# A change to a kernel

A Trainium2 kernel in raw Bass. Each change is traced through the code before it is run; then its result is given, and at the end why.

## The inputs

From the reference program:

~~~python
kernel_name = 'mk_cond_seq_d2_seqx_r4_7568c9'
~~~

The reference program's inputs, by name, type and shape:

~~~text
x: float32 [128, 64, 256]
cond_1024: float32 [128, 256]
L0_cond_mat_qkv_w: float32 [768, 256]
L0_cond_q_bias: float32 [256]
L0_cond_v_bias: float32 [256]
L0_cond_scale_mul: float32 [1, 16, 1, 1]
L0_cond_proj_w: float32 [256, 256]
L0_cond_proj_b: float32 [256]
L0_cond_ada_w: float32 [1536, 256]
L0_cond_ada_b: float32 [1536]
L0_cond_fc1_w: float32 [1024, 256]
L0_cond_fc1_b: float32 [1024]
L0_cond_fc2_w: float32 [256, 1024]
L0_cond_fc2_b: float32 [256]
L1_cond_norm_g: float32 [256]
L1_cond_norm_b: float32 [256]
L1_cond_Wq: float32 [256, 256]
L1_cond_bq: float32 [256]
L1_cond_Wk: float32 [256, 256]
L1_cond_bk: float32 [256]
L1_cond_Wv: float32 [256, 256]
L1_cond_bv: float32 [256]
L1_cond_emb_W: float32 [256, 512]
L1_cond_emb_b: float32 [512]
L1_cond_sn_g: float32 [256]
L1_cond_sn_b: float32 [256]
L1_cond_out_W: float32 [256, 256]
L1_cond_out_b: float32 [256]
~~~

## The kernel

This version passes the check below. Parts that the changes do not touch are left out, as marked.

~~~python
import math
from contextlib import ExitStack
import numpy as np
import concourse.bass as bass
from concourse import mybir
ALU = mybir.AluOpType
ACT = mybir.ActivationFunctionType
F32 = mybir.dt.float32
BF16 = mybir.dt.bfloat16
X_AXIS = mybir.AxisListType.X
P = 128
B, L, C = 128, 64, 256
H = 16
HD = C // H
D_FF = 1024
NC_ = C // P
SEQ = P // L
TILES = B // SEQ
UNROLL = 4
GROUPS = TILES // UNROLL
HPC = P // HD
G_ = HPC // 2
HI, LO = 0, 1
SPLITS = ((HI, HI), (HI, LO), (LO, HI))
# ... lines 25 to 28 left out
class Tile:
# ... lines 30 to 32 left out
    def slot(self, slots):
        return self.u % slots
    def since(self, slots, each=1):
        if isinstance(self.n, int) and self.n < slots:
            return None
        return (self.n + 1 - slots) * each
    def rows(self, x):
        return x[:, bass.ds(self.j, 1), self.u]
def pipeline(eng, stages, tiles=TILES, unroll=UNROLL, reach=4):
    deepest = max(lag for lag, _ in stages)
    ahead = min(lag for lag, _ in stages)
    first = -(-(deepest + reach) // unroll)
    last = tiles // unroll + ahead // unroll
    def step(j, u, known):
        for lag, stage in stages:
            if known and not 0 <= unroll * j + u - lag < tiles:
                continue
            stage(Tile(j, u - lag, unroll))
    for s in range(unroll * (ahead // unroll), unroll * first):
        step(0, s, True)
    with eng.Fori(first, last) as j:
        for u in range(unroll):
            step(j, u, False)
    for s in range(unroll * last, tiles + deepest):
        step(0, s, True)
# ... lines 58 to 68 left out
class Shared:
    def __init__(self, nc, ctx):
        def sb(name, shape, dt):
            return ctx.enter_context(nc.sbuf_tensor(name, shape, dt))
# ... lines 73 to 91 left out
        self.b_fc2 = sb("b_fc2", [P, C], F32)
# ... lines 93 to 104 left out
def setup(nc, m, x, cond, qkv_w, q_bias, v_bias, scale_mul, proj_w, proj_b, ada_w, ada_b,
          fc1_w, fc1_b, fc2_w, fc2_b, norm_g, norm_b, wq, bq, wk, bk, wv, bv,
          emb_w, emb_b, sn_g, sn_b, out_w, out_b):
    with ExitStack() as ctx:
        def sb(name, shape, dt=F32):
            return ctx.enter_context(nc.sbuf_tensor(name, shape, dt))
        def sem(name):
            return ctx.enter_context(nc.semaphore(name))
# ... lines 113 to 134 left out
        ps = [ctx.enter_context(nc.psum_tensor(f"set_ps{i}", [P, 512], F32)) for i in range(6)]
# ... lines 136 to 158 left out
        def row(a):
            return a[None, :].to_broadcast([P, a.shape[0]])
# ... lines 161 to 166 left out
        def _(sp):
            load(sp, [(cond_sb[:], cond)], cond_here)
            load(sp, [(w_ada[:], ada_w.rearrange(CHUNKED, p=P))], ada_here)
            load(sp, [(m.x_all[:, X_PARTS[0]:X_PARTS[1]], x_tiles(x)[:, X_PARTS[0]:X_PARTS[1]])], m.x_here[0])
            load(sp, [(qkv_full[:], qkv_w.rearrange(CHUNKED, p=P))], qkv_here)
            load(sp, [(w_emb[:], emb_w.rearrange(CHUNKED, p=P))], emb_here)
            load(sp, [(m.w_proj[:], proj_w.rearrange(CHUNKED, p=P))], attention_here)
            sp.wait_ge(gammas_made, 1)
            sp.dma_start(m.gammas, gamma_rows[:]).then_inc(gammas_stored, 16)
            sp.wait_ge(gammas_stored, 16)
            part = slice(X_PARTS[1], X_PARTS[2])
            load(sp, [(m.x_all[:, part], x_tiles(x)[:, part])], m.x_here[1])
            sp.wait_ge(attention_here, 16 * 2)
        @block.scalar
        def _(act):
            load(act, [(head_scale[:], scale_mul.rearrange("a h b c -> (a b c) h").to_broadcast([P, H]))], heads_here)
# ... lines 183 to 189 left out
            load(act, [(m.b_fc1[:], column(fc1_b)), (m.b_fc2[:], row(fc2_b))], m.ff_here)
# ... lines 191 to 197 left out
            act.activation(m.w_qkv[:, HI], qkv_full[:], ACT.Copy).then_inc(qkv_hi_made, 1)
        @block.gpsimd
        def _(pool):
# ... lines 201 to 211 left out
            pool.affine_select(out=band[:].rearrange("p (h e) -> p h e", e=HD),
                               in_=m.same_head[:].rearrange("p (h e) -> p h e", e=HD), compare_op=ALU.is_ge, fill=0.0,
                               base=0, pattern=[[-HD, HPC], [0, HD]], channel_multiplier=1).then_inc(consts_made, 1)
            pool.wait_ge(consts_made, 10)
            pool.affine_select(out=m.same_head[:].rearrange("p (h e) -> p h e", e=HD),
                               in_=band[:].rearrange("p (h e) -> p h e", e=HD), compare_op=ALU.is_ge, fill=0.0,
                               base=HD - 1, pattern=[[HD, HPC], [0, HD]], channel_multiplier=-1).then_inc(consts_made, 1)
# ... lines 219 to 223 left out
            pool.tensor_tensor(m.w_qkv[:, LO], qkv_full[:], m.w_qkv[:, HI], ALU.subtract)
# ... lines 225 to 255 left out
        def _(dve):
# ... lines 257 to 262 left out
            dve.tensor_scalar(top[:], top[:], -80.0, 0.0, ALU.add, ALU.max).then_inc(heads_made, 1)
            dve.wait_ge(heads_made, 3)
            dve.tensor_scalar(m.minus_shift[:], top[:], -1.0, None, ALU.mult)
# ... lines 266 to 278 left out
            dve.tensor_tensor(gamma_rows[:], ps[1][:], b_ada_row[:], ALU.add).then_inc(gammas_made, 1)
            dve.wait_ge(products, 2)
            for k, (to, one) in enumerate(((m.scale1, 1.0), (m.scale2, 1.0), (m.shift1, 0.0), (m.shift2, 0.0))):
                for c in range(NC_):
                    i = k * NC_ + c
                    dve.tensor_scalar(to[:, c, :], ps[2 + i // 4][:, (i % 4) * B:(i % 4 + 1) * B],
                                      b_ada[:, 2 * NC_ + i:2 * NC_ + i + 1], one, ALU.add, ALU.add)
            dve.wait_ge(emb_here, 16 * 4)
            dve.tensor_scalar(b_sn_half[:], b_sn[:], 0.5, None, ALU.mult).then_inc(b_halved, 1)
            dve.wait_ge(products, 3)
            for c in range(NC_):
                dve.tensor_scalar(scale_plus[:, c, :], ps[4][:, c * B:(c + 1) * B], b_emb[:, c:c + 1], 1.0,
                                  ALU.add, ALU.add).then_inc(modulations, 1)
                dve.tensor_scalar(m.shift3[:, c, :], ps[4][:, (NC_ + c) * B:(NC_ + c + 1) * B],
                                  b_emb[:, NC_ + c:NC_ + c + 1], 0.5, ALU.add, ALU.mult).then_inc(modulations, 1)
            dve.wait_ge(modulations, 4)
            dve.wait_ge(b_halved, 1)
            for c in range(NC_):
                dve.tensor_scalar(m.scale3[:, c, :], scale_plus[:, c, :], g_sn[:, c:c + 1], 0.5, ALU.mult, ALU.mult)
                dve.scalar_tensor_tensor(m.shift3[:, c, :], scale_plus[:, c, :], b_sn_half[:, c:c + 1], m.shift3[:, c, :],
                                         ALU.mult, ALU.add)
def x_tiles(x):
    return x.rearrange("(j u s) l c -> (s l) j u c", s=SEQ, u=UNROLL)
def reuse(eng, sem, tile, slots, each=1):
    count = tile.since(slots, each)
    if count is not None:
        eng.wait_ge(sem, count)
def bank_free(eng, sem, tile, offset, each=1):
    n = tile.n + offset
    if isinstance(n, int):
# ... lines 309 to 312 left out
def attention_pass(nc, m, x, fc1_w):
    PAIRS = H // 2
    VW = HD + 1
    FIRST_OF_PART = [UNROLL * g for g in X_PARTS[:3]]
    with ExitStack() as ctx:
        def sb(name, shape, dt=F32, slots=2):
            return [ctx.enter_context(nc.sbuf_tensor(f"{name}{i}", shape, dt)) for i in range(slots)]
        def sem(name):
            return ctx.enter_context(nc.semaphore(name))
# ... lines 322 to 328 left out
        v_split = sb("v_split", [P, 2, PAIRS, 2, HD], BF16, 4)
        v_pairs = sb("v_pairs", [P, SEQ, 2, 2, PAIRS, VW], BF16, 4)
# ... lines 331 to 336 left out
        k_pairs = sb("k_pairs", [P, 4, 2, NC_, SEQ, G_, 2, L], BF16, 1)[0]
        e_full = sb("e_full", [P, SEQ, PAIRS, L], F32, 1)[0]
        e_split = sb("e_split", [P, 2, SEQ, PAIRS, L], BF16)
# ... lines 340 to 342 left out
        gain = sb("gain", [P, 4, C], F32, 1)[0]
        branch = sb("branch", [P, C])
        ps_x = ctx.enter_context(nc.psum_tensor("ps_x", [P, 512], F32))
        ps_qk = ctx.enter_context(nc.psum_tensor("ps_qk", [P, 512], F32))
        ps_v = ctx.enter_context(nc.psum_tensor("ps_v", [P, 512], F32))
        ps_qkt = ctx.enter_context(nc.psum_tensor("ps_qkt", [P, 512], F32))
        ps_s = ctx.enter_context(nc.psum_tensor("ps_s", [P, SEQ, PAIRS, L], F32))
        ps_o = ctx.enter_context(nc.psum_tensor("ps_o", [P, SEQ, 512], F32))
        o_blocks = ps_o[:, :, 0:PAIRS // 2 * 4 * VW].rearrange(
            "p s (k g r e) -> p s k g r e", k=PAIRS // 2, g=2, r=2)
        ps_xt, ps_ot = ps_x[:, 0:C], ps_x[:, C:2 * C]
        ps_vv, ps_y = ps_v[:, 0:C], ps_v[:, C:2 * C]
        gain_here = [sem(f"gain_here{i}") for i in range(2)]
        k_pairs_here = [sem(f"k_pairs_here{i}") for i in range(2)]
        fc1_hi_made = sem("fc1_hi_made")
        cleared = sem("cleared")
        k_cleared = sem("k_cleared")
        ones_set = sem("ones_set")
        stats_made = sem("stats_made")
        mean_made = sem("mean_made")
        var_eps_made = sem("var_eps_made")
# ... lines 364 to 394 left out
        branch_made = sem("branch_made")
        x_updated = sem("x_updated")
        block = ctx.enter_context(nc.Block())
        gamma1 = m.gammas.rearrange("(j u s) n -> s j u n", s=SEQ, u=UNROLL)
        @block.sync
        def _(sp):
            def load_gain(t):
                if t.u % 2 == 0:
                    return
                if isinstance(t.n, int):
                    reuse(sp, branch_made, t, 4)
                for s in range(SEQ):
                    source = gamma1[s:s + 1, bass.ds(t.j, 1), t.u - 1:t.u + 1, 0:C]
                    sp.dma_start(gain[s * L:(s + 1) * L, t.u - 1:t.u + 1, :],
                                 source.rearrange("s j u n -> (s j) u n").to_broadcast([L, 2, C])
                                 ).then_inc(gain_here[t.u // 2], 16)
            def load_later(t):
                if isinstance(t.n, int) and t.n < GROUPS - X_PARTS[2]:
                    group = slice(X_PARTS[2] + t.n, X_PARTS[2] + t.n + 1)
                    sp.dma_start(m.x_all[:, group], x_tiles(x)[:, group]).then_inc(m.x_here[2], 16)
                if isinstance(t.n, int) and t.n == GROUPS - X_PARTS[2] - 1:
                    sp.dma_start(m.fc1_full[:], fc1_w.rearrange(CHUNKED, p=P)).then_inc(m.ff_here, 16)
            def place_k(t):
# ... lines 418 to 424 stand in the diff
                    for r in range(2):
                        rows = slice((2 * g + r) * HD, (2 * g + r + 1) * HD)
                        sp.dma_start(
                            k_pairs[rows, two, :, :, :, g, r, :].rearrange("p t a c s k -> p (t a c s) k"),
                            qk_t[rows, 1, two].rearrange("p t a c (s k) -> p (t a c s) k", s=SEQ)
                        ).then_inc(k_pairs_here[t.u // 2], 16)
            pipeline(sp, [(9, load_gain), (5, place_k), (0, load_later)])
            sp.wait_ge(x_updated, TILES)
# ... lines 433 to 445 stand in the diff
                pool.wait_ge(mean_made, t.n + 1)
                pool.tensor_tensor(rstd[t.slot(4)][:], mean_var[t.slot(4)][:, 1:2], m.eps_ln[:], ALU.add).then_inc(var_eps_made, 1)
                pool.wait_ge(var_eps_made, t.n + 1)
                pool.tensor_tensor(rstd[t.slot(4)][:], rstd[t.slot(4)][:], m.minus_half[:, 0:1], ALU.pow).then_inc(rstd_made, 1)
            def normalise(t):
                a = t.slot(2)
                pool.wait_ge(factors_made, t.n + 1)
                reuse(pool, qk_turned, t, 2)
                pool.tensor_tensor(heads(qk_hat[a][:]), heads(qk[a][:]), over_channels(factors[a][:]), ALU.mult
                                   ).then_inc(qk_hat_made, 1)
            def x1_low(t):
                a = t.slot(2)
                pool.wait_ge(x1_hi_made, t.n + 1)
                reuse(pool, qkv_done, t, 2)
                pool.tensor_tensor(x1_split[a][:, LO], x1_t[:], x1_split[a][:, HI], ALU.subtract).then_inc(x1_lo_made, 1)
            def add(t):
                a = t.slot(2)
                pool.wait_ge(branch_made, t.n + 1)
                pool.tensor_tensor(t.rows(m.x_all), t.rows(m.x_all), branch[a][:, None, :], ALU.add
                                   ).then_inc(x_updated, 1)
            def split_fc1(t):
                if isinstance(t.n, int) and t.n == TILES - 1:
                    pool.wait_ge(fc1_hi_made, 1)
                    pool.tensor_tensor(m.w_fc1[:, LO], m.fc1_full[:], m.w_fc1[:, HI], ALU.subtract)
            def e_lo(t):
                a = t.slot(2)
                pool.wait_ge(exp_made, t.n + 1)
# ... lines 473 to 479 stand in the diff
                a = t.slot(2)
                act.wait_ge(x1_made, t.n + 1)
                reuse(act, x1_lo_made, t, 1)
                for s in range(SEQ):
                    act.activation(x1_t[:, 1, s * L:(s + 1) * L], ps_xt[:, P + s * L:P + (s + 1) * L], ACT.Identity,
                                   bias=by_seq(m.shift1, 1, t, s), scale=by_seq(m.scale1, 1, t, s)
                                   ).then_inc(x1_second, 1)
            def x1_high(t):
                a = t.slot(2)
                act.wait_ge(x1_second, (t.n + 1) * SEQ)
                reuse(act, qkv_done, t, 2)
                act.activation(x1_split[a][:, HI], x1_t[:], ACT.Copy).then_inc(x1_hi_made, 1)
            def square(t):
                a = t.slot(2)
                act.wait_ge(qk_biased, t.n + 1)
                reuse(act, norms_made, t, 1)
                act.activation(squares[:], qk[a][:], ACT.Square).then_inc(squared, 1)
            def v_hi(t):
                a = t.slot(2)
                act.wait_ge(qkv_done, t.n + 1)
                reuse(act, v_placed, t, 4)
                act.activation(v_split[t.slot(4)][:, HI].rearrange("p k r e -> p (k r e)"), ps_vv, ACT.Copy
# ... lines 502 to 512 left out
            def qk_hi(t):
# ... lines 514 to 516 left out
                act.activation(qk_t[:, :, t.slot(4), HI].rearrange("p w c k -> p w (c k)"),
                               ps_qkt[:, :].rearrange("p (w k) -> p w k", w=2), ACT.Copy).then_inc(qk_hi_made, 1)
            def split_fc1(t):
                if isinstance(t.n, int) and t.n == TILES - 1:
                    act.wait_ge(m.ff_here, 16 * 3)
                    act.activation(m.w_fc1[:, HI], m.fc1_full[:], ACT.Copy).then_inc(fc1_hi_made, 1)
            def high_exponentials(t):
# ... lines 524 to 526 left out
                act.activation(flat(e_split[a][:, HI]), flat(ps_s[:]), ACT.Exp, bias=m.minus_shift[:])
# ... lines 528 to 537 left out
            pipeline(act, [(4, v_hi), (4, square), (2, modulate_second), (8, high_exponentials), (5, qk_hi),
                           (2, x1_high), (8, full_exponentials), (4, logs), (10, o_copy), (5, split_fc1),
                           (4, factor)])
        @block.tensor
        def _(pe):
            def project(t):
                a = t.slot(2)
                pe.wait_ge(o_t_made, t.n + 1)
                reuse(pe, branch_made, t, 1)
                bank_free(pe, v_lo_made, t, 7)
                pe.matmul(ps_y, m.ones[:], m.rows_proj, start=True, stop=False)
                for c in range(NC_):
                    last = pe.matmul(ps_y, o_t[a][:, c, :], m.w_proj[:, c, :], start=False, stop=(c == NC_ - 1))
# ... lines 551 to 559 left out
            def probs_v(t):
# ... lines 561 to 563 left out
                if isinstance(t.n, int) and t.n < 4:
                    pe.wait_ge(ones_set, 8)
                reuse(pe, o_made, t, 1)
                for s in range(SEQ):
                    for k in range(PAIRS // 2):
                        for i, (e, v) in enumerate(SPLITS):
                            last = pe.matmul(
                                o_blocks[:, s, k].rearrange("p g r e -> p (g r e)"),
                                e_split[a][:, e, s, 2 * k:2 * k + 2].rearrange("p k q -> p (k q)"),
                                v_pairs[t.slot(4)][:, s, v, :, 2 * k:2 * k + 2].rearrange("p r k e -> p k r e"),
                                start=(i == 0), stop=(i == 2))
                last.then_inc(pv_done, 1)
            def scores(t):
# ... lines 577 to 579 left out
                for s in range(SEQ):
                    for c in range(NC_):
                        for g in range(G_):
                            for i, (k, q) in enumerate(SPLITS):
                                last = pe.matmul(ps_s[:, s, G_ * c + g],
                                                 k_pairs[:, t.slot(4), k, c, s, g].rearrange("p r k -> p (r k)"),
                                                 qk_t[:, 0, t.slot(4), q, c, s * L:(s + 1) * L], start=(i == 0), stop=(i == 2))
# ... lines 587 to 594 left out
            def qkv(t):
# ... lines 596 to 604 left out
                bank_free(pe, branch_made, t, -8)
# ... lines 606 to 619 left out
            pipeline(pe, [(8, scores), (11, project), (5, turn_qk), (9, probs_v), (10, turn_o), (3, qkv), (1, turn_x)])
        @block.vector
        def _(dve):
            def reduce_norms(t):
# ... lines 624 to 626 left out
                dve.tensor_reduce(norms[a][:], heads(squares[:]), X_AXIS, ALU.add).then_inc(norms_made, 1)
                dve.wait_ge(norms_made, t.n + 1)
                dve.scalar_tensor_tensor(norms[a][:], norms[a][:], 1e-24, m.norm_weight[:], ALU.max, ALU.mult
                                         ).then_inc(norms_weighted, 1)
            def modulate(t):
# ... lines 632 to 634 left out
                for s in range(SEQ):
                    at = slice(s * L, (s + 1) * L)
                    last = dve.tensor_scalar(x1_t[:, 0, at], ps_xt[:, at], by_seq(m.scale1, 0, t, s),
                                             by_seq(m.shift1, 0, t, s), ALU.mult, ALU.add)
                last.then_inc(x1_made, 1)
            def residual(t):
                a = t.slot(2)
                dve.wait_ge(proj_done, t.n + 1)
                reuse(dve, x_updated, t, 2)
                dve.wait_ge(gain_here[t.u // 2], (t.j + 1) * 16 * SEQ)
                dve.tensor_tensor(branch[a][:], ps_y, gain[:, t.slot(4)], ALU.mult).then_inc(branch_made, 1)
            def v_low(t):
# ... lines 647 to 649 left out
                dve.tensor_tensor(v_split[t.slot(4)][:, LO].rearrange("p k r e -> p (k r e)"), ps_vv,
                                  v_split[t.slot(4)][:, HI].rearrange("p k r e -> p (k r e)"), ALU.subtract).then_inc(v_lo_made, 1)
            def place_v(t):
# ... lines 653 to 655 left out
                if isinstance(t.n, int) and t.n < 4:
                    dve.wait_ge(cleared, 4)
                for s in range(SEQ):
                    for r in range(2):
                        last = dve.tensor_copy(v_pairs[t.slot(4)][r * L:(r + 1) * L, s, :, r, :, 0:HD],
                                               v_split[t.slot(4)][s * L:(s + 1) * L, :, :, r, :])
                last.then_inc(v_placed, 1)
            def outputs(t):
                a = t.slot(2)
                dve.wait_ge(pv_done, t.n + 1)
                dve.reciprocal(inv_sum[a][:], o_blocks[:, :, :, 0, :, HD]).then_inc(sums_inverted, 1)
                dve.wait_ge(sums_inverted, t.n + 1)
                reuse(dve, o_turned, t, 1)
                for g in range(2):
                    for s in range(SEQ):
                        to = o_full[s * L:(s + 1) * L, :].rearrange("p (k g r e) -> p k g r e", g=2, r=2, e=HD)[:, :, g]
                        last = dve.tensor_tensor(
                            to, o_blocks[g * L:(g + 1) * L, s, :, g, :, 0:HD],
                            inv_sum[a][g * L:(g + 1) * L, s, :, :, None].to_broadcast([L, PAIRS // 2, 2, HD]), ALU.mult)
                last.then_inc(o_made, 1)
            def statistics(t):
                a = t.slot(2)
                if isinstance(t.n, int) and t.n in FIRST_OF_PART:
                    part = FIRST_OF_PART.index(t.n)
                    dve.wait_ge(m.x_here[part], 16 * (GROUPS - X_PARTS[2] if part == 2 else 1))
                if not isinstance(t.n, int) or t.n:
# ... lines 682 to 684 left out
                dve.bn_stats(stats[a][:], t.rows(m.x_all).rearrange("p j n -> p (j n)")).then_inc(stats_made, 1)
            def aggregate(t):
                a = t.slot(2)
                if isinstance(t.n, int) and t.n == TILES - 1:
                    dve.wait_ge(stats_made, TILES)
                    dve.wait_ge(x_hat_made, TILES - 4)
                dve.bn_aggr(mean_var[t.slot(4)][:], stats[a][:]).then_inc(mean_made, 1)
            def qk_lo(t):
                a = t.slot(2)
                dve.wait_ge(qk_hi_made, t.n + 1)
                dve.tensor_tensor(qk_t[:, :, t.slot(4), LO].rearrange("p w c k -> p w (c k)"),
                                  ps_qkt[:, :].rearrange("p (w k) -> p w k", w=2),
                                  qk_t[:, :, t.slot(4), HI].rearrange("p w c k -> p w (c k)"), ALU.subtract).then_inc(qk_lo_made, 1)
            def hat(t):
                a = t.slot(2)
                dve.wait_ge(rstd_made, t.n + 1)
                reuse(dve, x_hat_t, t, 2)
                dve.tensor_scalar(x_hat[a][:, None, :], t.rows(m.x_all), mean_var[t.slot(4)][:, 0:1], rstd[t.slot(4)][:],
                                  ALU.subtract, ALU.mult).then_inc(x_hat_made, 1)
            def biases(t):
                a = t.slot(2)
# ... lines 706 to 714 stand in the diff
    return a[:, :, None].to_broadcast([a.shape[0], a.shape[1], HD])
def flat(a):
    names = " ".join("abcdef"[:len(a.shape) - 1])
    return a.rearrange(f"p {names} -> p ({names})")
def by_seq(a, c, t, s):
    return a[:, c, :].rearrange("p (j k) -> p j k", k=UNROLL * SEQ)[:, bass.ds(t.j, 1), t.u * SEQ + s]
def feed_forward_pass(nc, m, fc2_w, wq, wk, wv, out_w):
    T = UNROLL
    BLOCKS = TILES // T
    F_CHUNKS = D_FF // P
    N = T * P
    with ExitStack() as ctx:
        def sb(name, shape, dt=F32, slots=2):
            return [ctx.enter_context(nc.sbuf_tensor(f"f_{name}{i}", shape, dt)) for i in range(slots)]
        def sem(name):
            return ctx.enter_context(nc.semaphore(f"f_{name}"))
        fc2_full = sb("fc2_full", [P, F_CHUNKS, C], F32, 1)[0]
        qvk3_full = fc2_full[:].rearrange("p f n -> p (f n)")[:, 0:NC_ * 3 * C].rearrange("p (c n) -> p c n", c=NC_)
        stats = sb("stats", [P, T, 6])
        mean_var = sb("mean_var", [P, T, 2])
        rstd = sb("rstd", [P, T])
        x_hat = sb("x_hat", [P, T, C])
# ... lines 737 to 740 left out
        gain = sb("gain", [P, T, C])
        branch = sb("branch", [P, T, C])
        ps_t = ctx.enter_context(nc.psum_tensor("f_ps_t", [P, NC_, N], F32))
        ps_h = [ctx.enter_context(nc.psum_tensor(f"f_ps_h{i}", [P, N], F32)) for i in range(4)]
        ps_y = ctx.enter_context(nc.psum_tensor("f_ps_y", [P, T, C], F32))
        gain_here = [sem(f"gain_here{i}") for i in range(2)]
        fc2_here = sem("fc2_here")
        qvk3_here = sem("qvk3_here")
        qvk3_hi_made = sem("qvk3_hi_made")
        w_hi_made = sem("w_hi_made")
        w_lo_made = sem("w_lo_made")
        stats_made = sem("stats_made")
        mean_made = sem("mean_made")
        var_eps_made = sem("var_eps_made")
        rstd_made = sem("rstd_made")
        x_hat_made = sem("x_hat_made")
        x_turned = sem("x_turned")
        x_scaled = sem("x_scaled")
        x2_made = sem("x2_made")
        x2_hi_made = sem("x2_hi_made")
        x2_lo_made = sem("x2_lo_made")
        fc1_done = sem("fc1_done")
        h_made = sem("h_made")
        h_lo_even = sem("h_lo_even")
        h_lo_odd = sem("h_lo_odd")
# ... lines 766 to 771 stand in the diff
        def rows(t):
            return m.x_all[:, bass.ds(t.n, 1)].rearrange("p b u n -> p (b u) n")
        def by_block(a, t):
            a = a[:].rearrange("p c (b s) -> p c b s", s=T * SEQ)[:, :, bass.ds(t.n, 1), :]
            return a.rearrange("p c b s -> p c (b s)")[:, :, :, None].to_broadcast([P, NC_, T * SEQ, L])
        def run(eng, stages):
            pipeline(eng, stages, BLOCKS, 2, 2)
        @block.sync
        def _(sp):
            sp.dma_start(fc2_full[:], fc2_w.rearrange(CHUNKED, p=P)).then_inc(fc2_here, 16)
            sp.dma_start(m.w_out3[:], out_w.rearrange(CHUNKED, p=P)).then_inc(m.linear_here, 16)
            sp.wait_ge(w_lo_made, 1)
            for k, source in enumerate((wq, wv, wk)):
                sp.dma_start(qvk3_full[:, :, k * C:(k + 1) * C], source.rearrange(CHUNKED, p=P)).then_inc(qvk3_here, 16)
            sp.wait_ge(m.linear_here, 16 * 4)
        @block.gpsimd
        def _(pool):
            def shift(t):
                pool.wait_ge(x_scaled, t.n + 1)
                pool.tensor_tensor(x2[:].rearrange("p c (s l) -> p c s l", l=L),
                                   x2[:].rearrange("p c (s l) -> p c s l", l=L), by_block(m.shift2, t), ALU.add
                                   ).then_inc(x2_made, 1)
            def rstd_of(t):
                a = t.slot(2)
                reuse(pool, x_hat_made, t, 2, T)
                pool.wait_ge(mean_made, (t.n + 1) * T)
                pool.tensor_tensor(rstd[a][:], mean_var[a][:, :, 1], m.eps_ln[:].to_broadcast([P, T]), ALU.add
                                   ).then_inc(var_eps_made, 1)
# ... lines 800 to 810 stand in the diff
            def split_fc2(t):
                if isinstance(t.n, int) and t.n == 0:
                    pool.wait_ge(w_hi_made, 1)
                    pool.tensor_tensor(m.w_fc2[:, LO], fc2_full[:], m.w_fc2[:, HI], ALU.subtract).then_inc(w_lo_made, 1)
            def split_qvk3(t):
                if isinstance(t.n, int) and t.n == BLOCKS - 1:
                    pool.wait_ge(qvk3_hi_made, 1)
                    pool.tensor_tensor(m.w_qvk3[:, LO], qvk3_full, m.w_qvk3[:, HI], ALU.subtract)
            def h_low_odd(t):
                a = t.slot(2)
                for f in range(1, F_CHUNKS, 2):
                    pool.wait_ge(h_made, t.n * F_CHUNKS + f + 1)
                    pool.tensor_tensor(h_split[a][:, LO, f], h[f % 4][:], h_split[a][:, HI, f], ALU.subtract
                                       ).then_inc(h_lo_odd, 1)
            run(pool, [(2, shift), (2, split_fc2), (0, rstd_of), (5, update), (5, add), (3, h_low_odd),
                       (3, split_qvk3)])
        @block.scalar
        def _(act):
            def load_gain(t):
                a = t.slot(2)
                reuse(act, branch_gained, t, 2)
                for s in range(SEQ):
                    source = gamma2[s:s + 1, bass.ds(t.n, 1), :, C:2 * C].rearrange("s b u n -> (s b) u n")
                    act.dma_start(gain[a][s * L:(s + 1) * L], source.to_broadcast([L, T, C])
                                  ).then_inc(gain_here[a], 16)
            def split_fc2(t):
                if isinstance(t.n, int) and t.n == 0:
                    act.wait_ge(fc2_here, 16)
                    act.activation(m.w_fc2[:, HI], fc2_full[:], ACT.Copy).then_inc(w_hi_made, 1)
            def split_qvk3(t):
                if isinstance(t.n, int) and t.n == BLOCKS - 1:
                    act.wait_ge(qvk3_here, 16 * 3)
                    act.activation(m.w_qvk3[:, HI], qvk3_full, ACT.Copy).then_inc(qvk3_hi_made, 1)
            def x2_high(t):
# ... lines 845 to 847 left out
                act.activation(x2_split[a][:, HI], x2[:], ACT.Copy).then_inc(x2_hi_made, 1)
            def gelus(t):
                a = t.slot(2)
                reuse(act, fc2_done, t, 2, 2)
                for f in range(F_CHUNKS):
                    act.wait_ge(fc1_done, t.n * F_CHUNKS + f + 1)
                    if f >= 4 or not isinstance(t.n, int) or t.n > 0:
                        half_way = t.n * (F_CHUNKS // 2) + f // 2 - 1
                        act.wait_ge(h_lo_odd if f % 2 else h_lo_even, half_way)
                    act.activation(h_split[a][:, HI, f], ps_h[f % 4][:], ACT.Gelu, bias=m.b_fc1[:, f:f + 1])
# ... lines 858 to 860 left out
        def _(pe):
            def fc2(t, tiles):
# ... lines 863 to 865 left out
                if isinstance(t.n, int) and t.n == 0:
                    pe.wait_ge(w_lo_made, 1)
                reuse(pe, branch_made, t, 1)
                for i in tiles:
                    for f in range(F_CHUNKS):
                        for k, (hs, ws) in enumerate(SPLITS):
                            last = pe.matmul(ps_y[:, i], h_split[a][:, hs, f, i * P:(i + 1) * P], m.w_fc2[:, ws, f],
                                             start=(f == 0 and k == 0), stop=(f == F_CHUNKS - 1 and k == 2))
                last.then_inc(fc2_done, 1)
            def fc2_first(t):
                fc2(t, range(T // 2))
            def fc2_second(t):
                fc2(t, range(T // 2, T))
            def turn_x(t):
                a = t.slot(2)
                pe.wait_ge(x_hat_made, (t.n + 1) * T)
                reuse(pe, x_scaled, t, 1)
                for i in range(T):
# ... lines 884 to 886 left out
            def fc1(t, chunks):
                a = t.slot(2)
                pe.wait_ge(x2_lo_made, t.n + 1)
                for f in chunks:
                    if f >= 4 or not isinstance(t.n, int) or t.n > 0:
# ... lines 892 to 903 left out
        def _(dve):
            def scale(t):
# ... lines 906 to 908 left out
                dve.tensor_tensor(x2[:].rearrange("p c (s l) -> p c s l", l=L),
                                  ps_t[:].rearrange("p c (s l) -> p c s l", l=L), by_block(m.scale2, t), ALU.mult
                                  ).then_inc(x_scaled, 1)
            def hat(t):
                a = t.slot(2)
                dve.wait_ge(rstd_made, t.n + 1)
                reuse(dve, x_turned, t, 2)
                for i in range(T):
                    dve.tensor_scalar(x_hat[a][:, i], rows(t)[:, i], mean_var[a][:, i, 0:1], rstd[a][:, i:i + 1],
                                      ALU.subtract, ALU.mult).then_inc(x_hat_made, 1)
            def statistics(t):
                a = t.slot(2)
                if not isinstance(t.n, int) or t.n:
                    dve.wait_ge(stats_made, t.n * T)
                reuse(dve, x_hat_made, t, 2, T)
                for i in range(T):
                    dve.bn_stats(stats[a][:, i], rows(t)[:, i]).then_inc(stats_made, 1)
            def aggregate(t):
                a = t.slot(2)
                if isinstance(t.n, int) and t.n == BLOCKS - 1:
                    dve.wait_ge(stats_made, BLOCKS * T)
                    dve.wait_ge(x_hat_made, (BLOCKS - 2) * T)
                for i in range(T):
                    dve.bn_aggr(mean_var[a][:, i], stats[a][:, i]).then_inc(mean_made, 1)
            def x2_low(t):
                a = t.slot(2)
# ... lines 935 to 941 stand in the diff
                dve.tensor_tensor(branch[a][:], ps_y[:], m.b_fc2[:, None, :].to_broadcast([P, T, C]), ALU.add
                                  ).then_inc(branch_made, 1)
            def h_low_even(t):
                a = t.slot(2)
                reuse(dve, fc2_done, t, 2, 2)
                for f in range(0, F_CHUNKS, 2):
                    dve.wait_ge(h_made, t.n * F_CHUNKS + f + 1)
# ... lines 949 to 955 stand in the diff
    NK = NC_ * SEQ
    with ExitStack() as ctx:
        def sb(name, shape, dt=F32, slots=2):
            return [ctx.enter_context(nc.sbuf_tensor(f"l_{name}{i}", shape, dt)) for i in range(slots)]
        def ps(name, shape):
            return ctx.enter_context(nc.psum_tensor(f"l_{name}", shape, F32))
        def sem(name):
            return ctx.enter_context(nc.semaphore(f"l_{name}"))
        stats = sb("stats", [P, 6])
        mean_var = sb("mean_var", [P, 2, 2])
        rstd = sb("rstd", [P, 2])
        x_hat = sb("x_hat", [P, C])
        x3_t = sb("x3_t", [P, NC_, P])
        x3_split = sb("x3_split", [P, 2, NC_, P], BF16)
        kq = sb("kq", [P, 2 * C], F32, 4)
        k_tops = sb("k_tops", [P, NC_, SEQ])
        k_shift = sb("k_shift", [P, NC_, SEQ])
        q_tops = sb("q_tops", [P, H])
        sums = sb("sums", [P, NK + H], F32, 4)
        v_split = sb("v_split", [P, 2, C], BF16, 4)
# ... lines 976 to 984 left out
        branch = sb("branch", [P, C])
# ... lines 986 to 990 left out
        ps_y = ps("ps_y", [P, C])
# ... lines 992 to 995 left out
        mean_made = sem("mean_made")
        var_eps_made = sem("var_eps_made")
# ... lines 998 to 1035 left out
        branch_made = sem("branch_made")
        x_updated = sem("x_updated")
# ... lines 1038 to 1040 left out
        def k_of(a):
            return a[:, 0:C].rearrange("p (k l) -> p k l", l=L)
        def q_of(a):
            return a[:, C:2 * C].rearrange("p (h e) -> p h e", e=HD)
        def by_token(a):
            return a[:, :, None].to_broadcast([P, NK, L])
        def by_seq_over_tokens(a, t):
            a = a[:].rearrange("p c (j u s) -> p c j u s", u=UNROLL, s=SEQ)[:, :, bass.ds(t.j, 1), t.u, :]
            return a.rearrange("p c j s -> p c (j s)")[:, :, :, None].to_broadcast([P, NC_, SEQ, L])
        def tokens_by_seq(a):
            return a.rearrange("p c (s l) -> p c s l", l=L)
        @block.sync
        def _(sp):
            sp.wait_ge(stored, 16 * GROUPS)
        @block.gpsimd
        def _(pool):
            def add(t):
                a = t.slot(2)
                pool.wait_ge(branch_made, t.n + 1)
                pool.tensor_tensor(t.rows(m.x_all), t.rows(m.x_all), branch[a][:, None, :], ALU.add
                                   ).then_inc(x_updated, 1)
            def silus(t):
# ... lines 1063 to 1065 left out
                pool.tensor_tensor(silu[a][:], tanh[a][:], z_t[a][:], ALU.mult).then_inc(silu_product, 1)
                pool.wait_ge(silu_product, t.n + 1)
                pool.tensor_tensor(silu[a][:], silu[a][:], z_t[a][:], ALU.add).then_inc(silu_made, 1)
            def kv_low(t):
# ... lines 1070 to 1072 left out
                pool.tensor_tensor(kv_split[a][:, LO], kv[a][:], kv_split[a][:, HI], ALU.subtract
                                   ).then_inc(kv_lo_made, 1)
            def softmax(t):
                a = t.slot(2)
                pool.wait_ge(sums_inverted, t.n + 1)
                pool.tensor_tensor(k_of(kq[t.slot(4)]), k_of(kq[t.slot(4)]), by_token(sums[t.slot(4)][:, 0:NK]), ALU.mult
                                   ).then_inc(softmax_made, 1)
                pool.tensor_tensor(q_of(kq[t.slot(4)]), q_of(kq[t.slot(4)]), over_channels(sums[t.slot(4)][:, NK:]), ALU.mult
                                   ).then_inc(softmax_made, 1)
            def inverse_deviations(t):
                a = t.slot(2)
                first = isinstance(t.n, int) and t.n < Y_GAP
# ... lines 1085 to 1088 left out
                power(a, slice(0, 1 if first else 2), t.n + 1)
            def last_inverse_deviations(t):
                if isinstance(t.n, int) and t.n + Y_GAP >= TILES:
                    pool.wait_ge(y_mean_made, t.n + 1)
                    reuse(pool, y_hat_made, t, 2)
                    power((t.n + Y_GAP) % 2, slice(1, 2), t.n + Y_GAP + 1)
            def power(a, which, nth):
                width = which.stop - which.start
                pool.tensor_tensor(rstd[a][:, which], mean_var[a][:, which, 1], m.eps_norm3[:].to_broadcast([P, width]),
                                   ALU.add).then_inc(var_eps_made, 1)
# ... lines 1099 to 1101 left out
            pipeline(pool, [(5, softmax), (7, kv_low), (-1, inverse_deviations), (Y_LAG, last_inverse_deviations),
                            (10, silus), (12, add)])
        @block.scalar
        def _(act):
            def load_gate(t):
                reuse(act, branch_made, t, 4)
                for s in range(SEQ):
                    source = gates[s:s + 1, bass.ds(t.j, 1), t.u, :].rearrange("s j n -> (s j) n")
                    act.dma_start(gate[t.slot(4)][s * L:(s + 1) * L], source.to_broadcast([L, C])
                                  ).then_inc(gate_here[t.slot(4)], 16)
            def store(t):
                if t.u == UNROLL - 1:
                    act.wait_ge(x_updated, t.n + 1)
                    act.dma_start(x_tiles(out)[:, bass.ds(t.j, 1)], m.x_all[:, bass.ds(t.j, 1)]).then_inc(stored, 16)
            def modulate(t):
# ... lines 1117 to 1119 left out
                for c in range(NC_):
                    for s in range(SEQ):
                        act.activation(z_t[a][:, c, s * L:(s + 1) * L], ps_yt[:, c, s * L:(s + 1) * L], ACT.Identity,
# ... lines 1123 to 1128 left out
            def kv_high(t):
# ... lines 1130 to 1132 left out
                act.activation(kv_split[a][:, HI], kv[a][:], ACT.Copy).then_inc(kv_hi_made, 1)
            def kq_high(t):
# ... lines 1135 to 1137 left out
                act.activation(kq_t[t.slot(4)][:, HI], ps_kq[:], ACT.Copy).then_inc(kq_hi_made, 1)
# ... lines 1139 to 1141 left out
            def k_exponentials(t):
# ... lines 1143 to 1145 left out
                for c in range(NC_):
                    for s in range(SEQ):
                        i = c * SEQ + s
                        act.activation(kq[t.slot(4)][:, i * L:(i + 1) * L], ps_k[:, c, s * L:(s + 1) * L], ACT.Exp,
                                       bias=k_shift[a][:, c, s:s + 1], accum_out=sums[t.slot(4)][:, i:i + 1]
                                       ).then_inc(k_exp_made, 1)
            def v_high(t):
# ... lines 1153 to 1155 left out
                act.activation(v_split[t.slot(4)][:, HI], ps_qv[:, C:2 * C], ACT.Copy).then_inc(v_hi_made, 1)
# ... lines 1157 to 1163 left out
            def x3_high(t):
# ... lines 1165 to 1167 left out
                act.activation(x3_split[a][:, HI], x3_t[a][:], ACT.Copy).then_inc(x3_hi_made, 1)
            pipeline(act, [(3, v_high), (1, affine), (9, load_gate), (1, x3_high), (5, kq_high),
# ... lines 1170 to 1172 left out
        def _(pe):
            def project(t):
                a = t.slot(2)
                pe.wait_ge(silu_made, t.n + 1)
                reuse(pe, branch_made, t, 1)
# ... lines 1178 to 1188 left out
            def q_kv(t):
# ... lines 1190 to 1192 left out
                for s in range(SEQ):
                    for c in range(NC_):
                        q_cols = C + c * P + s * L
                        for i, (q, w) in enumerate(SPLITS):
                            last = pe.matmul(ps_y[s * L:(s + 1) * L, c * P:(c + 1) * P],
                                             kq_t[t.slot(4)][:, q, q_cols:q_cols + L], kv_split[a][:, w, c, s],
                                             start=(i == 0), stop=(i == 2))
                last.then_inc(y_done, 1)
            def k_v(t):
# ... lines 1202 to 1205 left out
                for s in range(SEQ):
                    own = slice(s * L, (s + 1) * L)
                    for c in range(NC_):
                        chans = slice(c * P, (c + 1) * P)
# ... lines 1210 to 1223 left out
            def qkv(t):
# ... lines 1225 to 1234 left out
                for to in range(NC_):
                    cols = slice(2 * C + to * P, 2 * C + (to + 1) * P)
# ... lines 1237 to 1248 left out
            pipeline(pe, [(6, k_v), (5, turn_kq), (0, turn_x), (11, project), (2, qkv), (7, q_kv),
                          (Y_LAG, turn_y)])
        @block.vector
        def _(dve):
            def residual(t):
                a = t.slot(2)
                dve.wait_ge(out_done, t.n + 1)
                reuse(dve, x_updated, t, 2)
                dve.wait_ge(gate_here[t.slot(4)], (t.j + 1) * 16 * SEQ)
                dve.tensor_tensor(branch[a][:], ps_out[:], gate[t.slot(4)][:], ALU.mult).then_inc(branch_made, 1)
            def y_statistics(t):
# ... lines 1260 to 1262 left out
                dve.bn_stats(y_stats[a][:], ps_y[:]).then_inc(y_stats_made, 1)
            def y_aggregate(t):
                a = t.slot(2)
                if isinstance(t.n, int):
                    dve.wait_ge(y_stats_made, t.n + 1)
                dve.bn_aggr(mean_var[1 - a][:, 1], y_stats[a][:]).then_inc(y_mean_made, 1)
            def y_hats(t):
# ... lines 1270 to 1272 left out
                dve.tensor_scalar(y_hat[a][:], ps_y[:], mean_var[1 - a][:, 1, 0:1], rstd[1 - a][:, 1:2], ALU.subtract, ALU.mult
                                  ).then_inc(y_hat_made, 1)
            def mask(t):
# ... lines 1276 to 1278 left out
                dve.tensor_tensor(kv[a][:].rearrange("p c s l -> p (c s) l"), ps_kv[:].rearrange("p c s l -> p (c s) l"),
                                  m.same_head[:, None, :].to_broadcast([P, NC_ * SEQ, P]), ALU.mult
                                  ).then_inc(kv_masked, 1)
            def kq_low(t):
                a = t.slot(2)
                dve.wait_ge(kq_hi_made, t.n + 1)
                dve.tensor_tensor(kq_t[t.slot(4)][:, LO], ps_kq[:], kq_t[t.slot(4)][:, HI], ALU.subtract).then_inc(kq_lo_made, 1)
            def total(t):
                dve.wait_ge(q_exp_made, t.n + 1)
                dve.wait_ge(k_exp_made, (t.n + 1) * NK)
                dve.tensor_reduce(sums[t.slot(4)][:, NK:], q_of(kq[t.slot(4)]), X_AXIS, ALU.add).then_inc(sums_made, 1)
                dve.wait_ge(sums_made, t.n + 1)
                dve.reciprocal(sums[t.slot(4)][:], sums[t.slot(4)][:]).then_inc(sums_inverted, 1)
            def k_maxima(t):
                a = t.slot(2)
                dve.wait_ge(k_done, t.n + 1)
                dve.tensor_reduce(k_tops[a][:].rearrange("p c s -> p (c s)"),
                                  ps_k[:].rearrange("p c (s l) -> p (c s) l", l=L), X_AXIS, ALU.max
                                  ).then_inc(k_top_found, 1)
            def k_top_bias(t):
                a = t.slot(2)
                dve.wait_ge(k_top_found, t.n + 1)
                dve.tensor_tensor(k_tops[a][:], k_tops[a][:], k_bias, ALU.add).then_inc(k_top_biased, 1)
            def k_shifts(t):
# ... lines 1303 to 1305 left out
                if not isinstance(t.n, int):
                    dve.wait_ge(y_stats_made, t.n + 4 - Y_LAG)
                dve.tensor_tensor(k_shift[a][:], k_bias, k_tops[a][:], ALU.subtract).then_inc(k_shift_made, 1)
            def q_maxima(t):
# ... lines 1310 to 1312 left out
                dve.tensor_reduce(q_tops[a][:], ps_qv[:, 0:C].rearrange("p (h e) -> p h e", e=HD), X_AXIS, ALU.max
                                  ).then_inc(tops_made, 1)
            def q_lower(t):
# ... lines 1316 to 1318 left out
                dve.tensor_tensor(q_of(kq[t.slot(4)]), ps_qv[:, 0:C].rearrange("p (h e) -> p h e", e=HD),
                                  over_channels(q_tops[a][:]), ALU.subtract).then_inc(q_lowered, 1)
            def v_low(t):
                reuse(dve, kv_done, t, 4)
                dve.tensor_tensor(v_split[t.slot(4)][:, LO], ps_qv[:, C:2 * C], v_split[t.slot(4)][:, HI],
                                  ALU.subtract).then_inc(v_lo_made, 1)
            def statistics(t):
                a = t.slot(2)
                if not isinstance(t.n, int) or t.n:
                    dve.wait_ge(stats_made, t.n)
                reuse(dve, x_hat_made, t, 2)
                dve.bn_stats(stats[a][:], t.rows(m.x_all).rearrange("p j n -> p (j n)")).then_inc(stats_made, 1)
            def aggregate(t):
                a = t.slot(2)
                if isinstance(t.n, int) and t.n == TILES - 1:
# ... lines 1334 to 1336 left out
            def hat(t):
# ... lines 1338 to 1340 left out
                dve.tensor_scalar(x_hat[a][:, None, :], t.rows(m.x_all), mean_var[a][:, 0, 0:1], rstd[a][:, 0:1],
                                  ALU.subtract, ALU.mult).then_inc(x_hat_made, 1)
            k_bias = m.b_k3[:, :, None].to_broadcast([P, NC_, SEQ])
            def x3_low(t):
# ... lines 1345 to 1347 left out
                dve.tensor_tensor(x3_split[a][:, LO], x3_t[a][:], x3_split[a][:, HI], ALU.subtract).then_inc(x3_lo_made, 1)
            pipeline(dve, [(-2, statistics), (3, k_maxima), (Y_LAG, y_statistics), (3, q_maxima), (3, k_top_bias),
                           (-1, aggregate), (3, q_lower), (3, v_low), (3, k_shifts), (Y_LAG, y_aggregate),
                           (6, mask), (5, kq_low), (-1, hat), (4, total), (Y_LAG, y_hats), (1, x3_low),
                           (11, residual)])
# ... lines 1353 to 1358 left out
def kernel(**inputs):
# ... lines 1360 to 1363 left out
    for name in _INS:
        a = np.asarray(inputs[name])
        a = np.ascontiguousarray(a.T if name in _TURNED else a)
        arrays[f"in_{name}"] = a
        args.append(nc.dram_tensor(f"in_{name}", a.shape, mybir.dt.from_np(a.dtype), kind="ExternalInput").ap())
    args.append(nc.dram_tensor("out_0", (B, L, C), F32, kind="ExternalOutput").ap())
# ... lines 1370 to 1372 left out
~~~

## The check

Each version is built for the chip and then run in the instruction-level simulator with its race detector on. The run must end, and the outputs must be finite and agree with the reference within bounds. A version can fail by a data race, a semaphore race, a deadlock, NaN or inf, wrong values, a read of memory that it has not written, or a refusal by the build. The simulator fills memory that was never written with NaN and refuses most reads of bytes that still belong to an earlier tile.

## Change 1, to the kernel above

~~~diff
--- before.py
+++ after.py
@@ -418,7 +418,7 @@
                 if t.u % 2 == 0:
                     return
                 if isinstance(t.n, int) and t.n == 1:
-                    sp.wait_ge(k_cleared, 1)
+                    sp.wait_ge(k_cleared, 4)
                 sp.wait_ge(qk_lo_made, t.n + 1)
                 two = slice(t.u - 1, t.u + 1)
                 for g in range(G_):
@@ -433,13 +433,13 @@
             sp.wait_ge(m.ff_here, 16 * 3)
         @block.gpsimd
         def _(pool):
-            for a in range(4):
-                pool.memset(v_pairs[a][:], 0.0).then_inc(cleared, 1)
-            pool.wait_ge(cleared, 4)
-            for a in range(4):
-                for r in range(2):
-                    pool.memset(v_pairs[a][r * L:(r + 1) * L, :, HI, r, :, HD:VW], 1.0).then_inc(ones_set, 1)
-            pool.wait_ge(ones_set, 8)
+            def clear_v(t):
+                if isinstance(t.n, int) and t.n < 4:
+                    pool.memset(v_pairs[t.n][:], 0.0).then_inc(cleared, 1)
+                    pool.wait_ge(cleared, t.n + 1)
+                    for r in range(2):
+                        pool.memset(v_pairs[t.n][r * L:(r + 1) * L, :, HI, r, :, HD:VW], 1.0).then_inc(ones_set, 1)
+                    pool.wait_ge(ones_set, (t.n + 1) * 2)
             def rstd_of(t):
                 a = t.slot(2)
                 reuse(pool, x_hat_made, t, 4)
@@ -473,7 +473,8 @@
                 reuse(pool, pv_done, t, 2)
                 pool.tensor_tensor(flat(e_split[a][:, LO]), flat(e_full[:]), flat(e_split[a][:, HI]), ALU.subtract
                                    ).then_inc(e_lo_made, 1)
-            pipeline(pool, [(5, normalise), (1, rstd_of), (12, add), (2, x1_low), (8, e_lo), (8, split_fc1)])
+            pipeline(pool, [(5, normalise), (1, rstd_of), (12, add), (2, x1_low), (8, e_lo), (8, split_fc1),
+                            (1, clear_v)])
         @block.scalar
         def _(act):
             def modulate_second(t):
@@ -706,9 +707,11 @@
                 dve.wait_ge(qk_done, t.n + 1)
                 reuse(dve, qk_hat_made, t, 2)
                 dve.tensor_tensor(qk[a][:], ps_qk[:, :], m.b_qk[:], ALU.add).then_inc(qk_biased, 1)
-            dve.memset(k_pairs[:], 0.0).then_inc(k_cleared, 1)
+            def clear_k(t):
+                if isinstance(t.n, int) and t.n < 4:
+                    dve.memset(k_pairs[:, t.n], 0.0).then_inc(k_cleared, 1)
             pipeline(dve, [(4, biases), (2, modulate), (4, v_low), (10, outputs), (4, reduce_norms),
-                           (11, residual), (1, hat), (5, qk_lo), (-1, statistics), (6, place_v), (0, aggregate)])
+                           (11, residual), (1, hat), (5, qk_lo), (-1, statistics), (6, place_v), (0, aggregate), (1, clear_k)])
 def heads(a):
     return a.rearrange("p (h e) -> p h e", e=HD)
 def over_channels(a):
@@ -766,6 +769,8 @@
         fc2_done = sem("fc2_done")
         branch_made = sem("branch_made")
         branch_gained = sem("branch_gained")
+        last_branch_made = sem("last_branch_made")
+        last_branch_gained = sem("last_branch_gained")
         x_updated = sem("x_updated")
         block = ctx.enter_context(nc.Block())
         gamma2 = m.gammas.rearrange("(b u s) n -> s b u n", s=SEQ, u=T)
@@ -800,11 +805,15 @@
                 pool.wait_ge(var_eps_made, t.n + 1)
                 pool.tensor_tensor(rstd[a][:], rstd[a][:], m.minus_half[:], ALU.pow).then_inc(rstd_made, 1)
             def update(t):
+                if isinstance(t.n, int) and t.n == BLOCKS - 1:
+                    return
                 a = t.slot(2)
                 pool.wait_ge(branch_made, t.n + 1)
                 pool.wait_ge(gain_here[a], (t.j + 1) * 16 * SEQ)
                 pool.tensor_tensor(branch[a][:], branch[a][:], gain[a][:], ALU.mult).then_inc(branch_gained, 1)
             def add(t):
+                if isinstance(t.n, int) and t.n == BLOCKS - 1:
+                    return
                 a = t.slot(2)
                 pool.wait_ge(branch_gained, t.n + 1)
                 pool.tensor_tensor(rows(t), rows(t), branch[a][:], ALU.add).then_inc(x_updated, 1)
@@ -935,7 +944,25 @@
                 dve.wait_ge(x2_hi_made, t.n + 1)
                 reuse(dve, fc1_done, t, 2, F_CHUNKS)
                 dve.tensor_tensor(x2_split[a][:, LO], x2[:], x2_split[a][:, HI], ALU.subtract).then_inc(x2_lo_made, 1)
+            def last_residual(t):
+                if not (isinstance(t.n, int) and t.n == BLOCKS - 1):
+                    return
+                a = t.slot(2)
+                reuse(dve, x_updated, t, 2)
+                dve.wait_ge(gain_here[a], (t.j + 1) * 16 * SEQ)
+                for k in range(2):
+                    half = slice(k * T // 2, (k + 1) * T // 2)
+                    dve.wait_ge(fc2_done, t.n * 2 + k + 1)
+                    dve.tensor_tensor(branch[a][:, half], ps_y[:, half], m.b_fc2[:, None, :].to_broadcast([P, T // 2, C]),
+                                      ALU.add).then_inc(last_branch_made, 1)
+                    dve.wait_ge(last_branch_made, k + 1)
+                    dve.tensor_tensor(branch[a][:, half], branch[a][:, half], gain[a][:, half], ALU.mult
+                                      ).then_inc(last_branch_gained, 1)
+                    dve.wait_ge(last_branch_gained, k + 1)
+                    dve.tensor_tensor(rows(t)[:, half], rows(t)[:, half], branch[a][:, half], ALU.add)
             def residual(t):
+                if isinstance(t.n, int) and t.n == BLOCKS - 1:
+                    return
                 a = t.slot(2)
                 dve.wait_ge(fc2_done, (t.n + 1) * 2)
                 reuse(dve, x_updated, t, 2)
@@ -949,7 +976,7 @@
                     dve.tensor_tensor(h_split[a][:, LO, f], h[f % 4][:], h_split[a][:, HI, f], ALU.subtract
                                       ).then_inc(h_lo_even, 1)
             run(dve, [(2, scale), (1, hat), (-1, statistics), (0, aggregate), (2, x2_low), (3, h_low_even),
-                      (4, residual)])
+                      (4, residual), (4, last_residual)])
 def linear_pass(nc, m, cond, out):
     Y_LAG = 8
     Y_GAP = Y_LAG + 1
~~~

### Trace

1. The hunks, in order.
 - `place_k` on sync: the wait on `k_cleared` goes from 1 to 4.
 - Attention gpsimd: the eager clearing of `v_pairs` becomes stage `clear_v`; it touches `cleared` and `ones_set`.
 - The gpsimd pipeline gains `(1, clear_v)`.
 - Attention vector: the single `memset(k_pairs[:])` becomes stage `clear_k`, one slot per tile, at lag 1.
 - Feed-forward: two new semaphores, `last_branch_made` and `last_branch_gained`.
 - gpsimd `update` and `add` return for tile BLOCKS-1.
 - vector gains `last_residual`, and `residual` returns for BLOCKS-1; `(4, last_residual)` joins the run.

2. Constants: SEQ = 2, TILES = 64, UNROLL = 4, GROUPS = 16, H = 16, HD = 16, G_ = 4, VW = 17. In the feed-forward pass T = 4 and BLOCKS = 16, with `pipeline(eng, stages, BLOCKS, 2, 2)`.

3. Is `clear_v` emitted for exactly tiles 0 to 3? On gpsimd deepest = 12 and ahead = 1, so first = 4 and the prologue is s = 0..15. Lag 1 gives t.n = 0..3 at s = 1..4, all plain ints. Loop tiles have a symbolic n and fail the `isinstance` test. Four clears bring `cleared` to 4, and eight memsets of ones bring `ones_set` to 8, matching `dve.wait_ge(cleared, 4)` and `pe.wait_ge(ones_set, 8)`.

4. Are the clear and the ones in one slot ordered? For n = 0: memset, `cleared` = 1, wait for 1, two memsets of ones, `ones_set` = 2, wait for 2. For n = 3: wait for 4, then wait for 8. The Trainium skill warns that successive Pool instructions are no barrier between Q7 cores; the wait on `cleared` stands between the overlapping writes, so nothing is open there.

5. Can the later clearing close a cycle? The vector engine meets `cleared >= 4` first in `place_v(0)` at its s = 6. gpsimd reaches `clear_v(3)` at s = 4, behind `rstd_of(3)` and `x1_low(2)`. `rstd_of(3)` needs `mean_made` 4, from `aggregate(3)` at vector s = 3. `x1_low(2)` needs `x1_hi_made` 3, fed by `modulate(2)` at vector s = 4, and `qkv_done >= 1`, from `qkv(0)` at tensor s = 3. The printed waits among these lead to vector steps no later than 4, before `place_v(0)`. The tensor engine's `probs_v(0)` is at its s = 9. No cycle shows.

6. Does `place_v` collide with the ones? It writes columns `0:HD`, the ones sit in `HD:VW`: disjoint bytes. Moreover `cleared` reaches 4 only after `ones_set` has been waited to 6, so slots 0 to 2 are finished; slot 3's ones precede `x1_low(3)` on gpsimd, which `qkv(3)`, and hence `place_v(3)`, follows. Later tiles reuse slots behind these.

7. `clear_k`: on vector deepest = 11 and ahead = -1, so the prologue is s = -4..15. t.n = 0..3 falls at s = 1..4, the last stage of each step. Each writes `k_pairs[:, n]`, 2*2*2*4*2*64 = 4096 contiguous bf16 elements; four slots cover the buffer. Legal form? The old memset took the whole contiguous tensor with one more dimension; a slice at one leading index stays contiguous.

8. Is every k DMA behind all four clears? `place_k` returns for even t.u, so its first tile is n = 1 at sync s = 6. There `sp.wait_ge(k_cleared, 4)` stands ahead of the DMAs, and only four increments exist, all from vector, so a value of 4 means all four memsets completed. n = 3, writing slots 2 and 3, is later on the same sequencer. sync would have waited for `qk_lo_made` 2 (vector s = 5) regardless, so the new wait cannot hold up anything vector needs before s = 4. The off-diagonal zeros reach the tensor engine through DMA completion. Some wait lines of `scores` are left out, but they are unchanged.

9. Removed waits: the gpsimd prologue's `cleared >= 4` and `ones_set >= 8` guarded only `v_pairs`; both are replaced by the per-slot waits.

10. Feed-forward: is tile 15 always an int? Vector: deepest 4, ahead -1, first = 3, last = 8 - 1 = 7; the loop covers steps 6..13 and the epilogue 14..19, so tile 15 at lag 4 is s = 19. gpsimd: deepest 5, first = 4, last = 8; the loop is steps 8..15 and tile 15 at lag 5 is s = 20. Both are in epilogues. Symbolic tiles in `last_residual` hit the return, and `residual` does tiles 0..14.

11. Totals fall to 15 for `branch_made`, `branch_gained` and `x_updated`. Does any printed wait ask for 16? `fc2` has `reuse(pe, branch_made, t, 1)`: for n = 15 that is 15, reached by `residual(14)`. `load_gain` has `reuse(act, branch_gained, t, 2)`: for n = 15 it is 14. sync in this pass waits only on weights. None asks for 16.

12. `last_residual` by numbers: a = 1. `reuse(dve, x_updated, t, 2)` waits for 14, so `add(13)`, the last reader of `branch[1]`, is done. `gain_here[1] >= (7+1)*32 = 256` is all eight loads into that slot. `add(13)` sits at gpsimd s = 18 and needs `branch_made` 14 from vector s = 17; no dependence on `last_residual` of tile 15.

13. k = 0: half = 0:2, wait `fc2_done >= 31`. Could 31 mean something other than the first half of tile 15? Were `fc2_first(t+1)` issued before `fc2_second(t)`, its wait for `branch_made >= t+1` would never end, because `residual(t)` needs both halves. So both halves of a tile come before the next tile's, likely first, then second, as they are named, and matmuls complete in program order; 31 is then `fc2_first(15)`.

14. PSUM: vector reads `ps_y[:, 0:2]` while the tensor engine may write `ps_y[:, 2:4]`. The skill's PSUM page makes two engines in one bank and quadrant a collision. Each half is 2*256*4 = 2048 B, one whole bank. `ps_t` takes 4096 B, the four `ps_h` 2048 B each, `ps_y` 4096 B: all whole banks, eight in total, so the halves lie in different banks. k = 1 waits for 32.

15. Read-after-write on vector: the bias add increments `last_branch_made`, waited at k+1; the multiply increments `last_branch_gained`, waited at k+1; then `rows(t)[:, half]` is added to. The halves 0:2 and 2:4 cover all four tiles. Inputs to tensor_tensor: at most one from PSUM, all starting at partition 0.

16. Does another engine touch `rows(15)` or `branch[1]`? gpsimd's `update(14)` and `add(14)` use `branch[0]` and block 14. `hat(15)` read the rows long before, and `fc2_done` depends on it. The final add has no increment; the next reader is in `linear_pass`, after the block ends. Other cross-pass results (`m.w_qvk3[:, LO]`, `m.w_fc1[:, LO]`) likewise carry no increment and are read in a later block.

17. Weighing: nothing found fails. The riskiest new access is the read of the first half of `ps_y` under running matmuls; `dve.wait_ge(fc2_done, t.n * 2 + k + 1)` and the one-bank halves close it. The arithmetic per element is unchanged. The forecast is a pass, with the unseen wait lines as remaining doubt.

Verdict before the run: it passes the check (chance of passing: 90 in 100).

### Result

The version passed the check.

## Why change 1 passed

A near version failed with a data race:

~~~text
RaceCondition: Serialization hazard (Pool instruction with Q7 core 0 writing SBUF partitions 64-79 then Pool instruction with Q7 core 4 writing SBUF partitions 64-79): the earlier instruction is Pool instruction #26 and engine Pool is only synchronized with Pool instructions through #24 when the current instruction issues; two Q7 cores both reading, or both writing, the same 16 SBUF partitions at the same time can corrupt data and hang the Pool engine (seen on trn2 hardware). Make the Pool engine wait for the earlier instruction's completion before it issues the current one.
Earlier instruction:
[cut]
~~~

From that version to this one:

~~~diff
--- before.py
+++ after.py
@@ -440,4 +440,5 @@
                     for r in range(2):
                         pool.memset(v_pairs[t.n][r * L:(r + 1) * L, :, HI, r, :, HD:VW], 1.0).then_inc(ones_set, 1)
+                    pool.wait_ge(ones_set, (t.n + 1) * 2)
             def rstd_of(t):
                 a = t.slot(2)
@@ -769,4 +770,6 @@
         branch_made = sem("branch_made")
         branch_gained = sem("branch_gained")
+        last_branch_made = sem("last_branch_made")
+        last_branch_gained = sem("last_branch_gained")
         x_updated = sem("x_updated")
         block = ctx.enter_context(nc.Block())
@@ -952,10 +955,10 @@
                     dve.wait_ge(fc2_done, t.n * 2 + k + 1)
                     dve.tensor_tensor(branch[a][:, half], ps_y[:, half], m.b_fc2[:, None, :].to_broadcast([P, T // 2, C]),
-                                      ALU.add).then_inc(branch_made, 1)
-                    dve.wait_ge(branch_made, t.n + k + 1)
+                                      ALU.add).then_inc(last_branch_made, 1)
+                    dve.wait_ge(last_branch_made, k + 1)
                     dve.tensor_tensor(branch[a][:, half], branch[a][:, half], gain[a][:, half], ALU.mult
-                                      ).then_inc(branch_gained, 1)
-                    dve.wait_ge(branch_gained, t.n + k + 1)
-                    dve.tensor_tensor(rows(t)[:, half], rows(t)[:, half], branch[a][:, half], ALU.add).then_inc(x_updated, 1)
+                                      ).then_inc(last_branch_gained, 1)
+                    dve.wait_ge(last_branch_gained, k + 1)
+                    dve.tensor_tensor(rows(t)[:, half], rows(t)[:, half], branch[a][:, half], ALU.add)
             def residual(t):
                 if isinstance(t.n, int) and t.n == BLOCKS - 1:
~~~

The easiest place to break was the tail of `clear_v`. For r = 1 the ones memset starts at partition 64, so Q7 core 0 writes partitions 64-79. The next Pool instruction over all 128 partitions has core 4 on 64-79. With n = 0 at s = 1, that is likely `rstd_of(1)`'s first `tensor_tensor` at s = 2. The buffers differ, but the rule goes by partitions: two cores both writing the same 16 must not overlap in time.

Here `pool.wait_ge(ones_set, (t.n + 1) * 2)` waits for both memsets before `clear_v` ends. The near version lacked it. Its message fits: Pool was synchronized through #24, likely the clearing memset covered by `pool.wait_ge(cleared, t.n + 1)`, while #26 is likely the r = 1 memset. Before its first `tensor_tensor`, `rstd_of(1)` waits only for `mean_made`, which orders nothing against #26.

The rule comes from the message. The Trainium skill supplies its basis: successive Pool instructions do not synchronise the cores. In the original kernel the closing `pool.wait_ge(ones_set, 8)` gave this protection.

On a chip. No chip run of this version is shown, and a pass in the simulator leaves that open.

The trace in hindsight. The forecast was right. Step 4 listed the deciding wait but credited only the `cleared` wait; the Q7 overlap after the ones memsets was not tested. Step 9 is false: the removed waits "guarded only `v_pairs`"; the closing `ones_set` wait also kept the r = 1 memset apart from the following Pool instruction. Step 8 is false: "`qk_lo_made` 2 (vector s = 5)"; `qk_lo` has lag 5, so tile 1 runs at s = 6, still after the last `clear_k` at s = 4. Step 17 named the `ps_y` halves as riskiest; that reading holds, but the near failure lay in `clear_v`. Step 12 leaned on the left-out `Tile` lines for j = 7, and step 5 on partly hidden waits. The pass settles both for the checker.

To carry over. When Pool memsets starting at partition 64 are moved in among other Pool work, check that a Pool wait on their completion precedes the next Pool instruction writing those partitions from another start, even in a different buffer.
